# A change to a kernel

A Trainium2 kernel in Tile for eight cores. Each change is traced through the code before it is run; then its result is given, and at the end why.

## The inputs

From the reference program:

~~~python
kernel_name = 'mk_sandwich_d2_jaxref_r8_3f8e07'
~~~

The reference program's inputs, by name, type and shape, before any split over the cores:

~~~text
L0_attn_x: bfloat16 [1, 2048, 128]
L0_attn_w_qkv: bfloat16 [384, 128]
L0_attn_w_proj: bfloat16 [128, 128]
L0_attn_b_proj: bfloat16 [128]
L0_ffn_gate_w: bfloat16 [8, 128]
L0_ffn_expert_w: bfloat16 [8, 128, 128]
L1_attn_Wq: bfloat16 [128, 128]
L1_attn_bq: bfloat16 [128]
L1_attn_Wk: bfloat16 [128, 128]
L1_attn_bk: bfloat16 [128]
L1_attn_Wv: bfloat16 [128, 128]
L1_attn_bv: bfloat16 [128]
L1_attn_Wo: bfloat16 [128, 128]
L1_attn_bo: bfloat16 [128]
L1_ffn_w_router: bfloat16 [128, 8]
L1_ffn_w_gating: bfloat16 [128, 8]
L1_ffn_w_gate: bfloat16 [8, 128, 512]
L1_ffn_w_up: bfloat16 [8, 128, 512]
L1_ffn_w_down: bfloat16 [8, 512, 128]
~~~

## The kernel

This version passes the check below.

~~~python
import heapq
import numpy as np
import concourse.bass as bass
import concourse.tile as tile
from concourse import mybir
F32 = mybir.dt.float32
BF16 = mybir.dt.bfloat16
U32 = mybir.dt.uint32
I32 = mybir.dt.int32
ALU = mybir.AluOpType
ACTF = mybir.ActivationFunctionType
AX = mybir.AxisListType
GROUP = [list(range(8))]
EPS = 1e-5
SCALE = 8.0 ** -0.5
L_LO, L_HI = 1e-20, 1e30
CHUNKS = [(0, 128), (128, 64), (192, 64)]
BIG = 1e30
def input_shard_spec():
    return {}
def kernel(tc: tile.TileContext, ins: dict, outs: list) -> None:
    nc = tc.nc
    out = outs[0]
    full = {k: v[tuple(slice(None) for _ in v.shape)] for k, v in ins.items()}
    K(nc, tc, full, out).run()
def width(ap):
    n = 1
    for d in ap.shape[1:]:
        n *= d
    return n
def estimate(eng, op, args, kw):
    out = kw.get("out", args[0] if args else None)
    if out is None or not hasattr(out, "shape"):
        return 0.1
    n = width(out)
    if eng == "tensor":
        if op == "transpose":
            return out.shape[1] / 1200
        if kw["lhsT"].shape[0] <= 64 and kw["rhs"].shape[0] == 64:
            return 0.016 + n / 4000 if n <= 18 else 0.05 + n / 2000
        return 0.01 + n / 2000
    if eng == "scalar":
        return 0.055 + n / 1200
    if eng == "vector":
        if op in ("bn_stats", "tensor_reduce"):
            n = width(args[1])
        return 0.1 + n / 960 if op != "copy16" else 0.1
    if eng == "gpsimd":
        if kw.get("op") == ALU.pow:
            return 0.35 + 0.16 * n
        return 0.18 + n / (1000 if op == "memset" else 500)
    return 0.0
class Engine:
    def __init__(self, eng, name, sched):
        self.eng, self.name, self.sched = eng, name, sched
    def __getattr__(self, op):
        f = getattr(self.eng, op)
        if not callable(f) or op.startswith("remote") or op in ("partition_id", "dma_start"):
            return f
        def call(*args, **kw):
            self.sched.traced(self.name, estimate(self.name, op, args, kw))
            return f(*args, **kw)
        return call
class Core:
    def __init__(self, nc, sched):
        self.nc = nc
        for name in ("tensor", "vector", "scalar", "gpsimd"):
            setattr(self, name, Engine(getattr(nc, name), name, sched))
    def __getattr__(self, k):
        return getattr(self.nc, k)
class Threads:
    def __init__(self):
        self.heap, self.n, self.now, self.cur, self.last = [], 0, 0.0, 0.0, None
        self.low, self.lows, self.highs = False, set(), set()
        self.free = dict.fromkeys(("tensor", "vector", "scalar", "gpsimd"), 0.0)
    def traced(self, eng, cost):
        start = max(self.free[eng], self.cur + (0.15 if self.last not in (None, eng) else 0.0))
        self.cur = self.free[eng] = start + cost
        self.last = eng
    def fork(self):
        self.cur, self.last = self.now, None
    def spawn(self, gen, at=None, low=None):
        self.n += 1
        if low is not None:
            (self.lows if low else self.highs).add(self.n)
        heapq.heappush(self.heap, (self.now if at is None else at, self.n, gen))
    def run(self):
        while self.heap:
            self.now, n, gen = heapq.heappop(self.heap)
            if n in self.lows:
                due = min([t for t, m, _ in self.heap if m in self.highs], default=1e9)
                if due < self.now + 0.3:
                    heapq.heappush(self.heap, (due + 0.05, n, gen))
                    continue
            assert self.now < 1000
            self.fork()
            self.low = n in self.lows
            _a = self.nc.next_id()
            dt = next(gen, None)
            print('@@', gen.__name__, n, self.now, _a, self.nc.next_id(), ' '.join('%.2f' % v for v in self.free.values()), flush=True)
            if dt is None:
                continue
            if isinstance(dt, At):
                at = max(dt.t, self.now)
            elif dt == 0:
                at = self.now
            elif self.last is None:
                at = self.now + dt
            else:
                at = self.cur + (0.05 if self.last == "scalar" else 0.15)
            heapq.heappush(self.heap, (at, n, gen))
class At:
    def __init__(self, t):
        self.t = t
def drain(g):
    for _ in g:
        pass
class K:
    def __init__(self, nc, tc, ins, out):
        self.threads = Threads()
        self.nc, self.tc, self.ins, self.out = Core(nc, self.threads), tc, ins, out
        self.slots, self.banks, self.busy = [0.0, 0.0], [], 0
        self.exps = [0.0]
    def run(self):
        tc = self.tc
        with (
            tc.sbuf_pool(name="const", bufs=1) as self.cp,
            tc.sbuf_pool(name="work", bufs=2) as self.wp,
            tc.sbuf_pool(name="ptile", bufs=4) as self.pp,
            tc.psum_pool(name="ps_s", bufs=2) as self.ps_s,
            tc.psum_pool(name="ps_o", bufs=2) as self.ps_o,
            tc.psum_pool(name="ps_m", bufs=2) as self.ps_m,
        ):
            self.body()
    def m_tile(self, shape, dt=F32):
        return self.ps_m.tile(shape, dt, name="misc")
    def slot(self, shape, dt=F32):
        th = self.threads
        while True:
            n = sum(t <= th.now for t in self.slots)
            if n > (th.low and self.busy > 0):
                break
            yield At(min([th.now + 0.1] + [t for t in self.slots if t > th.now]))
        self.slots.pop(0)
        return self.m_tile(shape, dt)
    def bank(self):
        th = self.threads
        while True:
            for b in self.banks:
                if b[0] <= th.now:
                    self.banks.remove(b)
                    return b[1], b[1]
            if sum(t <= th.now for t in self.slots) > (th.low and self.busy > 0):
                self.slots.pop(0)
                return self.m_tile([128, 512])[:], None
            yield At(min([th.now + 0.1] + [t for t in self.slots if t > th.now]))
    def rel_bank(self, h):
        if h is None:
            self.rel()
        else:
            self.banks.append((self.threads.cur, h))
            self.banks.sort(key=lambda b: b[0])
    def rel(self):
        self.slots.append(self.threads.cur)
        self.slots.sort()
    def transpose_to(self, dst, src, eng=None):
        nc = self.nc
        n = src.shape[1]
        p = src.shape[0]
        t = self.m_tile([n, p], BF16)
        nc.tensor.transpose(t[:], src, self.ident[:p, :p])
        (eng or nc.vector).tensor_copy(dst, t[:])
    def rsqrt(self, v, name, eps=EPS):
        nc = self.nc
        p, n = v.shape[0], v.shape[1]
        r = self.wp.tile([128, n], F32, name=name)
        if eps is not None:
            ve = self.wp.tile([128, n], F32, name=name + "e")
            nc.gpsimd.tensor_scalar(ve[:p], v, eps, None, op0=ALU.add)
            v = ve[:p]
        nc.gpsimd.tensor_tensor(r[:p], v, self.mhalf[:p, 0:n], op=ALU.pow)
        return r
    def stats(self, src, tag):
        nc = self.nc
        p = src.shape[0]
        st = self.wp.tile([128, 6], F32, name="st" + tag)
        mv = self.wp.tile([128, 2], F32, name="mv" + tag)
        nc.vector.bn_stats(st[:p], src)
        nc.vector.bn_aggr(mv[:p], st[:p])
        return mv
    def col(self, name):
        return self.wp.tile([128, 1], F32, name=name)
    def cov2(self, a, b, tag):
        p = a.shape[0]
        junk = self.wp.tile([128, 128], F32, name="junk")
        c = self.col("cov" + tag)
        self.nc.vector.scalar_tensor_tensor(junk[:p], a, 2.0 / 128, b, op0=ALU.mult, op1=ALU.mult, accum_out=c[:p])
        return c
    def var_sum(self, va, ra, c2, vb, tag):
        nc = self.nc
        p = va.shape[0]
        t, v = self.col("vs" + tag), self.col("vt" + tag)
        nc.vector.tensor_scalar(t[:p], va, ra, c2, op0=ALU.mult, op1=ALU.add)
        nc.vector.tensor_scalar(v[:p], t[:p], ra, vb, op0=ALU.mult, op1=ALU.add)
        return v
    def body(self):
        nc, tc, ins, cp, wp = self.nc, self.tc, self.ins, self.cp, self.wp
        x = ins["L0_attn_x"]
        nc.scalar.preload_act_table_set("exp_and_others")
        xall = cp.tile([128, 16, 128], BF16, name="xall")
        xsrc = x[0].rearrange("(p t) c -> p t c", t=16)
        wqkv0 = cp.tile([128, 3, 128], BF16, name="wqkv0")
        groups = [(0, 2), (2, 2), (4, 4), (8, 4), (12, 4)]
        nc.sync.dma_start(out=xall[:, 0:2, :], in_=xsrc[:, 0:2, :])
        nc.sync.dma_start(out=wqkv0[:], in_=ins["L0_attn_w_qkv"].rearrange("(a p) c -> p a c", a=3))
        pid = nc.scalar.partition_id()
        xo = cp.tile([128, 2, 128], BF16, name="xo")
        xv = x[0].rearrange("(h i r) ch -> i h r ch", h=2, r=8)
        nc.scalar.dma_start(out=xo[:, 0, :], in_=xv[:, 0, bass.ds(pid, 1), :].rearrange("i r ch -> i (r ch)"))
        for t0, n in groups[1:]:
            nc.sync.dma_start(out=xall[:, t0:t0 + n, :], in_=xsrc[:, t0:t0 + n, :])
        nc.scalar.dma_start(out=xo[:, 1, :], in_=xv[:, 1, bass.ds(pid, 1), :].rearrange("i r ch -> i (r ch)"))
        tab = np.zeros((8, 128, 16), np.float32)
        kr, ki = np.divmod(np.arange(128), 16)
        for r in range(8):
            tab[r] = (8 * ki + kr)[:, None] <= (8 * np.arange(16) + r)[None, :]
        dtab = nc.inline_tensor(tab, name="dmask_tab")
        dm32 = cp.tile([128, 16], F32, name="dm32")
        nc.scalar.dma_start(out=dm32[:], in_=dtab[bass.ds(pid, 1), :, :])
        rtab = np.zeros((8, 128, 8), np.float32)
        for r in range(8):
            rtab[r] = np.where(np.arange(8) <= r, 0.0, -BIG)[None, :]
        rtab = nc.inline_tensor(rtab, name="rmask_tab")
        self.rm32 = cp.tile([128, 8], F32, name="rm32")
        nc.scalar.dma_start(out=self.rm32[:], in_=rtab[bass.ds(pid, 1), :, :])
        ones = cp.tile([128, 512], BF16, name="ones")
        nc.vector.memset(ones[:, 0:256], 1.0)
        nc.vector.memset(ones[:, 256:512], 1.0)
        self.ones = ones
        self.ident = cp.tile([128, 128], BF16, name="ident")
        nc.gpsimd.affine_select(out=self.ident[:], in_=ones[:, 0:128], pattern=[[-1, 128]], compare_op=ALU.is_equal,
                                fill=0.0, base=0, channel_multiplier=1)
        self.mhalf = cp.tile([128, 4], F32, name="mhalf")
        nc.vector.memset(self.mhalf[:], -0.5)
        hm8 = cp.tile([128, 16], BF16, name="hm8")
        nc.gpsimd.affine_select(out=hm8[:], in_=ones[:, 0:16], pattern=[[-8, 16]], compare_op=ALU.is_ge,
                                fill=0.0, base=0, channel_multiplier=1)
        nc.gpsimd.affine_select(out=hm8[:], in_=hm8[:], pattern=[[8, 16]], compare_op=ALU.is_ge,
                                fill=0.0, base=7, channel_multiplier=-1)
        nc.gpsimd.tensor_tensor(hm8[:, 0:8], hm8[:, 0:8], hm8[:, 8:16], op=ALU.add)
        hm = cp.tile([128, 8, 128], BF16, name="hmask")
        nc.scalar.copy(hm[:], hm8[:, 0:8].unsqueeze(2).broadcast_to([128, 8, 128]))
        self.hmask = hm
        def transposed(src, name, act=False):
            n = src.shape[0]
            t = yield from self.slot([128, n], BF16)
            nc.tensor.transpose(t[:], src, self.ident[:n, :n])
            yield 0.45
            d = cp.tile([128, n], BF16, name=name)
            (nc.scalar.copy if act else nc.vector.tensor_copy)(d[:], t[:])
            self.rel()
            self.wt[name] = d
            yield 0.15
        def layer(tag, **kw):
            return dict(tag=tag, kT=cp.tile([128, 2048], BF16, name=f"kT{tag}"),
                        v=cp.tile([128, 16, 16, 9], BF16, name=f"v{tag}"),
                        qm=[cp.tile([128, 8, n], BF16, name=f"qm{tag}{c}") for c, (_, n) in enumerate(CHUNKS)], **kw)
        L0 = self.L0 = layer("0", wqT="wqT0", wkT="wkT0", wvT="wvT0", kb=None, qb=None)
        L1 = self.L1 = layer("1", wqT="wqT1", wkT="wkT1", wvT="wvT1", kb=None, qb=None)
        self.wt = {}
        self.ready = {}
        nc.scalar.copy(L0["v"][:, :, :, 8:9], ones[:, 0:256].rearrange("p (a b c) -> p a b c", a=16, c=1))
        xoT = cp.tile([128, 2, 128], BF16, name="xoT")
        def own(h, cs):
            xn = wp.tile([128, 128], BF16, name="xn")
            mv = self.stats(xo[:, h, :], "q")
            r = self.rsqrt(mv[:, 1:2], "rsq")
            yield 1.4
            nc.vector.tensor_scalar(xn[:], xo[:, h, :], mv[:, 0:1], r[:], op0=ALU.subtract, op1=ALU.mult)
            yield 0.35
            t = yield from self.slot([128, 128], BF16)
            nc.tensor.transpose(t[:], xn[:], self.ident[:])
            yield 0.25
            nc.vector.tensor_copy(xoT[:, h, :], t[:])
            self.rel()
            yield 0.25
            for c in cs:
                t0, n = CHUNKS[c]
                yield from self.make_q(L0, xoT[:, h, t0 - 128 * h:t0 - 128 * h + n], c, pool=(h == 1))
        def group(t0, n, early):
            mv = wp.tile([128, 4, 2], F32, name="mvx")
            st = wp.tile([128, 4, 6], F32, name="stx")
            for i in range(n):
                nc.vector.bn_stats(st[:, i], xall[:, t0 + i, :])
            for i in range(n):
                nc.vector.bn_aggr(mv[:, i, :], st[:, i])
            r = self.rsqrt(mv[:, 0:n, 1], "rsx")
            yield 0.42 * n + 1.0
            xh = wp.tile([128, 4, 128], BF16, name="xh")
            for i in range(n):
                nc.vector.tensor_scalar(xh[:, i], xall[:, t0 + i, :], mv[:, i, 0:1], r[:, i:i + 1],
                                        op0=ALU.subtract, op1=ALU.mult)
            yield 0.22 * n + (0.15 if early else 0.5)
            tp = yield from self.slot([128, n, 128], BF16)
            for i in range(n):
                nc.tensor.transpose(tp[:, i, :], xh[:, i], self.ident[:])
            yield 0.08 * n + 0.2
            xT = wp.tile([128, 4, 128], BF16, name="xT")
            (nc.scalar.copy if early else nc.vector.tensor_copy)(xT[:, 0:n], tp[:])
            self.rel()
            yield 0.08 * n + (0.2 if early else 0.4)
            yield from self.make_kv(L0, xT[:, 0:n].rearrange("p a b -> p (a b)"), [xT[:, i, :] for i in range(n)],
                                    t0, early)
        def load_w(name, shape, src, eng=None):
            t = cp.tile(shape, BF16, name=name)
            (eng or nc.sync).dma_start(out=t[:], in_=src)
            return t
        xoc = [xo[:, 0, :]]
        for c in (1, 2):
            t = cp.tile([64, 128], BF16, name=f"xo{c}")
            nc.sync.dma_start(out=t[:], in_=xo[64 * c - 64:64 * c, 1, :])
            xoc.append(t[:])
        self.xo = xoc
        wp0 = load_w("wp0", [128, 128], ins["L0_attn_w_proj"])
        bp0 = load_w("bp0", [1, 128], ins["L0_attn_b_proj"].unsqueeze(0))
        gw = load_w("gw", [8, 128], ins["L0_ffn_gate_w"])
        w1 = {k: load_w("w1" + k, [128, 128], ins["L1_attn_W" + k]) for k in "qkvo"}
        ew = load_w("ew", [128, 8, 128], ins["L0_ffn_expert_w"].rearrange("e f h -> f e h"))
        bo = load_w("bo", [1, 128], ins["L1_attn_bo"].unsqueeze(0))
        bcol = {}
        for k in "qk":
            t = cp.tile([128, 1], BF16, name="bcol" + k)
            nc.sync.dma_start(out=t[:], in_=ins["L1_attn_b" + k].unsqueeze(1))
            bcol[k] = t
        bv = load_w("bv", [128, 1], ins["L1_attn_bv"].unsqueeze(1))
        wrg = cp.tile([128, 2, 8], BF16, name="wrg")
        nc.sync.dma_start(out=wrg[:, 0, :], in_=ins["L1_ffn_w_router"])
        nc.sync.dma_start(out=wrg[:, 1, :], in_=ins["L1_ffn_w_gating"])
        wg = load_w("wg", [128, 8, 512], ins["L1_ffn_w_gate"].rearrange("e h f -> h e f"))
        wu = load_w("wu", [128, 8, 512], ins["L1_ffn_w_up"].rearrange("e h f -> h e f"))
        wd = load_w("wd", [128, 8, 4, 128], ins["L1_ffn_w_down"].rearrange("e (t p) h -> p e t h", p=128))
        self.w = dict(bp0=bp0, wrg=wrg, wg=wg, wu=wu, wd=wd)
        def proj(src, name):
            while name not in self.perm:
                yield 0.3
            perm = self.perm[name]
            yield from transposed(src, name)
            r = {1: [self.wt[name]], 2: []}
            for a in range(2):
                d = cp.tile([64, 128], BF16, name=f"{name}h{a}")
                t = yield from self.slot([64, 128], BF16)
                nc.tensor.transpose(t[:], perm[:, a].rearrange("o p d -> o (p d)"), self.ident[:])
                yield 0.4
                nc.vector.tensor_copy(d[:], t[:])
                self.rel()
                yield 0.2
                r[2].append(d)
            self.wt[name] = r
        self.perm = {}
        def fills():
            self.rl = cp.tile([128, 6, 16], F32, name="rl")
            nc.gpsimd.memset(self.rl[:], 1.0)
            self.neg = cp.tile([128, 2], F32, name="neg")
            nc.gpsimd.memset(self.neg[:, 0:1], -1.0)
            nc.gpsimd.memset(self.neg[:, 1:2], -10.0)
            self.ident32 = cp.tile([128, 128], F32, name="ident32")
            nc.gpsimd.tensor_copy(self.ident32[:], self.ident[:])
            yield 1.0
            iota8 = cp.tile([128, 8], F32, name="iota8")
            nc.gpsimd.iota(iota8[:], pattern=[[1, 8]], base=0, channel_multiplier=0,
                           allow_small_or_imprecise_dtypes=True)
            self.iota8 = iota8
            self.pz = {}
            for n in (128, 64):
                for j in range(n // 16):
                    t = cp.tile([128, 16, n], BF16, name=f"pz{n}_{j}")
                    if j:
                        nc.gpsimd.memset(t[:, :, 0:16 * j], 0.0)
                        yield 0.4 * j
                    self.pz[n, j] = t
            nc.gpsimd.memset(L1["v"][:, :, :, 8:9], 1.0)
            yield 1.5
            self.dmask = cp.tile([128, 16], BF16, name="dmask")
            nc.gpsimd.tensor_copy(self.dmask[:], dm32[:])
            for k in "qk":
                t32 = cp.tile([128, 1], F32, name="bcol32" + k)
                nc.gpsimd.tensor_copy(t32[:], bcol[k][:])
                L1[k + "b"] = t32
            for k, src in (("wpT", wp0), ("woT", w1["o"])):
                perm = cp.tile([128, 2, 8, 8], BF16, name="perm" + k)
                nc.gpsimd.tensor_copy(perm[:], src[:].rearrange("o (p a d) -> o a p d", a=2, d=8))
                self.perm[k] = perm
        def prep():
            yield 0.5
            yield from proj(wp0[:], "wpT")
            yield from transposed(gw[:], "gwT")
            ewT = cp.tile([128, 8, 128], BF16, name="ewT")
            for e in range(0, 8, 4):
                t = yield from self.slot([128, 4, 128], BF16)
                for i in range(4):
                    nc.tensor.transpose(t[:, i, :], ew[:, e + i, :], self.ident[:])
                yield 0.7
                nc.vector.tensor_copy(ewT[:, e:e + 4, :], t[:])
                self.rel()
                yield 0.4
            self.wt["ewT"] = ewT
            yield from transposed(w1["q"][:], "wqT1")
            yield from transposed(w1["k"][:], "wkT1")
            yield from transposed(w1["v"][:], "wvT1")
            yield from proj(w1["o"][:], "woT")
            bps = yield from self.slot([1, 128])
            nc.tensor.matmul(bps[:], lhsT=bv[:], rhs=self.wt["woT"][1][0][:], start=True, stop=True)
            yield 0.4
            bo1 = cp.tile([1, 128], BF16, name="bo1")
            nc.vector.tensor_add(bo1[:], bps[:], bo[:])
            self.rel()
            self.w["bo1"] = bo1
        self.xoc, self.vxe, self.mx = [None] * 3, [None] * 3, [None] * 3
        def center(c):
            n = CHUNKS[c][1]
            st = wp.tile([128, 6], F32, name="sto")
            mv = cp.tile([128, 2], F32, name=f"mvo{c}")
            nc.vector.bn_stats(st[:n], xoc[c])
            nc.vector.bn_aggr(mv[:n], st[:n])
            yield 0.6
            xc = cp.tile([128, 128], F32, name=f"xoc{c}")
            nc.vector.tensor_scalar(xc[:n], xoc[c], mv[:n, 0:1], None, op0=ALU.subtract)
            ve = cp.tile([128, 1], F32, name=f"vxe{c}")
            nc.vector.tensor_scalar(ve[:n], mv[:n, 1:2], EPS, None, op0=ALU.add)
            self.xoc[c], self.vxe[c], self.mx[c] = xc, ve, mv[:n, 0:1]
            yield 0.4
        def chain(*gens):
            for g in gens:
                yield from g
        self.every = [cp.tile([128, 8, n], BF16, name=f"every{c}") for c, (_, n) in enumerate(CHUNKS)]
        self.x2 = [None] * 3
        E = mybir.EngineType
        with tc.manual_schedule(engines={E.PE, E.Activation, E.DVE, E.Pool}):
            th = self.threads; th.nc = nc
            th.spawn(chain(transposed(wqkv0[:, 1, :], "wkT0", True), transposed(wqkv0[:, 0, :], "wqT0", True),
                           transposed(wqkv0[:, 2, :], "wvT0", act=True)), 2.9)
            th.spawn(own(0, [0]), 3.7)
            for (t0, n), at in zip(groups, (2.4, 5.0, 8.5, 14.0, 20.0)):
                th.spawn(group(t0, n, t0 == 0), at)
            th.spawn(chain(own(1, [1, 2]), center(0), center(1), center(2)), 24.0)
            th.spawn(fills(), 6.0)
            th.spawn(prep(), 25.0)
            th.spawn(self.stream(), 5.0)
            th.run()
            rv = self.flag_value()
        with tc.If(rv > 0, preferred_fallthrough_block=False):
            self.safe()
    def safe(self):
        L0, L1 = self.L0, self.L1
        self.threads.now, self.slots = float("inf"), [0.0, 0.0]
        self.banks, self.threads.low = [], False
        self.causal_bias()
        for c in range(3):
            keys = [(k, None) for k in range(16)]
            drain(self.att(L0, c, keys, shift=self.true_max(L0, c, keys)))
            drain(self.mid(c))
        for c in range(3):
            drain(self.att(L1, c, self.keys1(c), shift=self.true_max(L1, c, self.keys1(c))))
            drain(self.tail(c))
    def keys1(self, c):
        t0, n = CHUNKS[c]
        return [(k, None) for k in range(t0 // 16)] + [(t0 // 16 + j, j) for j in range(n // 16)]
    def causal_bias(self):
        nc, cp = self.nc, self.cp
        st = cp.tile([128, 8, 8, 16], BF16, name="cb")
        eq = cp.tile([128, 8, 8, 16], BF16, name="cbe")
        nc.gpsimd.memset(st[:], 0.0)
        nc.gpsimd.affine_select(out=st[:], in_=st[:], pattern=[[-16, 8], [0, 8], [-1, 16]], compare_op=ALU.is_ge,
                                fill=-BIG, base=0, channel_multiplier=1)
        nc.gpsimd.memset(eq[:], 1.0)
        nc.gpsimd.affine_select(out=eq[:], in_=eq[:], pattern=[[-16, 8], [0, 8], [-1, 16]], compare_op=ALU.is_equal,
                                fill=0.0, base=0, channel_multiplier=1)
        for j in range(8):
            nc.vector.tensor_tensor(eq[:, j], eq[:, j], self.rm32[:].unsqueeze(2).broadcast_to([128, 8, 16]),
                                    op=ALU.mult)
            nc.vector.tensor_tensor(st[:, j], st[:, j], eq[:, j], op=ALU.add)
        self.cb = st
    def true_max(self, L, c, keys):
        nc, wp = self.nc, self.wp
        n = CHUNKS[c][1]
        nm = wp.tile([128, 16], F32, name="tm")
        nc.vector.memset(nm[:n], -BIG)
        for i in range(0, len(keys), 4):
            part = keys[i:i + 4]
            k0 = part[0][0]
            for h in range(16):
                p = slice(64 * (h // 8), 64 * (h // 8) + 64)
                s = self.m_tile([128, 4, 128])
                nc.tensor.matmul(s[:n].rearrange("p b k -> p (b k)"), lhsT=L["qm"][c][p, h % 8, :],
                                 rhs=L["kT"][p, 128 * k0:128 * k0 + 512], start=True, stop=True)
                src = s[:n]
                if part[0][1] is not None:
                    j0 = part[0][1]
                    sb = self.cp.tile([128, 4, 128], F32, name="tmb")
                    nc.vector.tensor_tensor(sb[:n], s[:n], self.cb[:n, j0:j0 + 4].rearrange("p j r i -> p j (r i)"),
                                            op=ALU.add)
                    src = sb[:n]
                m1 = wp.tile([128, 1], F32, name="tm1")
                nc.vector.tensor_reduce(m1[:n], src, axis=AX.XY, op=ALU.max)
                nc.vector.tensor_tensor(nm[:n, h:h + 1], nm[:n, h:h + 1], m1[:n], op=ALU.max)
        nb = wp.tile([128, 16], BF16, name="tmn")
        nc.vector.tensor_scalar(nb[:n], nm[:n], -1.0, None, op0=ALU.mult)
        t = self.m_tile([16, n], BF16)
        nc.tensor.transpose(t[:], nb[:n], self.ident[:n, :n])
        mT = wp.tile([16, n], BF16, name=f"tmT{n}")
        nc.vector.tensor_copy(mT[:], t[:])
        row = self.cp.tile([1, 16, n], BF16, name=f"tmrow{n}")
        for h in range(16):
            nc.sync.dma_start(out=row[:, h, :], in_=mT[h:h + 1, :])
        return row[:]
    def make_q(self, L, xT, c, pool=False):
        nc = self.nc
        n = CHUNKS[c][1]
        q = yield from self.slot([128, n])
        nc.tensor.matmul(q[:], lhsT=self.wt[L["wqT"]][:], rhs=xT, start=True, stop=True)
        yield 0.4
        qs = self.wp.tile([128, n], BF16, name=f"qs{n}")
        if L["qb"] is None:
            nc.vector.tensor_copy(qs[:], q[:])
        else:
            nc.vector.tensor_scalar(qs[:], q[:], L["qb"][:], None, op0=ALU.add)
        self.rel()
        if pool:
            yield 0.4
        (nc.gpsimd if pool else nc.vector).tensor_tensor(
            L["qm"][c][:], self.hmask[:, :, 0:n], qs[:].unsqueeze(1).broadcast_to([128, 8, n]), op=ALU.mult)
        self.ready["q", L["tag"], c] = self.threads.cur + 0.1
    def make_kv(self, L, kmov, vst, k0, early=False):
        nc = self.nc
        n = len(vst)
        k = yield from self.slot([128, 128 * n])
        nc.tensor.matmul(k[:], lhsT=self.wt[L["wkT"]][:], rhs=kmov, start=True, stop=True)
        yield 0.25 + 0.1 * n
        dst = L["kT"][:, 128 * k0:128 * (k0 + n)]
        if L["kb"] is None:
            (nc.scalar.copy if early else nc.vector.tensor_copy)(dst, k[:])
        else:
            nc.vector.tensor_scalar(dst, k[:], L["kb"][:], None, op0=ALU.add)
        self.rel()
        tk = self.threads.cur + 0.1
        yield 0
        v = yield from self.slot([128, n, 128])
        for i in range(n):
            nc.tensor.matmul(v[:, i, :], lhsT=vst[i], rhs=self.wt[L["wvT"]][:], start=True, stop=True)
        for b in range(n):
            self.ready["k", L["tag"], k0 + b] = tk
        yield 0.26 * n + 0.2
        self.rel()
        (nc.scalar.copy if early else nc.vector.tensor_copy)(L["v"][:, k0:k0 + n, :, 0:8], v[:].rearrange("p a (h d) -> p a h d", d=8))
    def kv_from(self, L, c):
        nc = self.nc
        t0, n = CHUNKS[c]
        J = n // 16
        eb = self.cp.tile([128, J, 8, 16], BF16, name=f"eb{n}")
        nc.vector.tensor_copy(eb[:].rearrange("p j r c -> p r j c"),
                              self.every[c][:].rearrange("p r (j c) -> p r j c", c=16))
        yield 0.5
        for g in range(J // 4):
            kmov = eb[:, 4 * g:4 * g + 4].rearrange("p j r c -> p (j r c)")
            vst = [eb[:, 4 * g + i].rearrange("p r c -> p (r c)") for i in range(4)]
            yield from self.make_kv(L, kmov, vst, t0 // 16 + 4 * g)
            yield 0.5
    def stream(self):
        L0, L1 = self.L0, self.L1
        full0 = [(k, None) for k in range(16)]
        pend = []
        for L, c in ((L0, 0), (L0, 1), (L0, 2), (L1, 0), (L1, 1), (L1, 2)):
            yield from self.att(L, c, full0 if L is L0 else self.keys1(c), pend)
        while pend:
            pend.pop(0)()
            yield 0
        for i in (-2, -1):
            t = self.ps_s.tile([128, 2, 512], F32, name="s")
            self.banks += [(self.exps[i], t[:, b, :]) for b in range(2)]
    def att(self, L, c, keys, pend=None, shift=None):
        nc = self.nc
        n = CHUNKS[c][1]
        qm = L["qm"][c]
        q = 128 // n
        nu = 2 // q
        hb = 8 // nu
        units = [(kb, j, u) for kb, j in keys for u in range(nu)]
        alone = pend is None
        if alone:
            pend = []
        box = []
        def pv(m, pt, kb, u):
            def go():
                if not box:
                    box.extend(self.ps_o.tile([128, 512], F32, name="o")[:, 0:144].rearrange(
                        "p (h d) -> p h d", d=9 * q) for _ in range(2))
                last = m == len(units) - 1
                for b in range(2):
                    for i in range(0, hb, q):
                        h = 8 * b + hb * u + i
                        for r in range(2):
                            p = slice(64 * r, 64 * r + 64)
                            nc.tensor.matmul(box[r][:, h // q, :],
                                             lhsT=pt[p, b, i:i + q, :].rearrange("p h q -> p (h q)"),
                                             rhs=L["v"][p, kb, h:h + q, :].rearrange("p h d -> p (h d)"),
                                             start=(m == 0 and b == 0 and i == 0),
                                             stop=(last and b == 1 and i + q == hb), skip_group_check=True)
                if last:
                    self.o = tuple(box)
                    if not alone:
                        self.threads.spawn(self.mid(c) if L is self.L0 else self.tail(c),
                                       self.threads.cur + 0.2, L is self.L1 and c < 2)
            return go
        mask, th = None, self.threads
        for m, (kb, j, u) in enumerate(units):
            while not alone:
                at = [self.ready.get(k) for k in (("q", L["tag"], c), ("k", L["tag"], kb))]
                if None not in at and max(at) <= th.now:
                    break
                yield At(th.now + 0.1 if None in at else max(at))
            s = self.ps_s.tile([128, 2, 512], F32, name="s")
            c0 = 16 * (j or 0)
            w = n - c0
            for b in range(2):
                p = slice(64 * b, 64 * b + 64)
                nc.tensor.matmul(s[:, b, 0:hb * w], lhsT=L["kT"][p, 128 * kb:128 * kb + 128],
                                 rhs=qm[p, hb * u:hb * u + hb, c0:n], start=True, stop=shift is None)
            if shift:
                for b in range(2):
                    nc.tensor.matmul(s[:, b, 0:hb * w], lhsT=self.ones[0:1, 0:128],
                                     rhs=shift[:, 8 * b + hb * u:8 * b + hb * u + hb, c0:n], start=False, stop=True)
            if mask:
                cur = th.cur, th.last
                th.fork()
                mask()
                mask = None
                th.cur, th.last = cur
            if j is None:
                pt = self.pp.tile([128, 1024], BF16, name="pt")
                nc.scalar.activation(pt[:], s[:].rearrange("p u n -> p (u n)"), ACTF.Exp, scale=SCALE)
                pt = pt[:].rearrange("p (b h q) -> p b h q", b=2, q=n)
            else:
                pt = self.pz[n, j][:].rearrange("p (b h) q -> p b h q", b=2)[:, :, hb * u:hb * u + hb, :]
                nc.scalar.activation(pt[:, :, :, c0:n], s[:, :, 0:hb * w].rearrange("p b (h w) -> p b h w", w=w),
                                     ACTF.Exp, scale=SCALE)
                def mask(pt=pt, c0=c0):
                    dg = pt[:, :, :, c0:c0 + 16]
                    nc.vector.tensor_tensor(
                        dg, dg, self.dmask[:].unsqueeze(1).unsqueeze(1).broadcast_to([128, 2, hb, 16]), op=ALU.mult)
                if m == len(units) - 1:
                    mask()
                    mask = None
            self.exps.append(th.cur)
            th.fork()
            pend.append(pv(m, pt, kb, u))
            while len(pend) > (2 if j is None else 3):
                pend.pop(0)()
            yield At(self.exps[-2])
        while alone and pend:
            pend.pop(0)()
    def attn_out(self, c, wname, brow, layer, box):
        nc, wp = self.nc, self.wp
        n = CHUNKS[c][1]
        o = self.o
        tag = f"{layer}"
        q = 128 // n
        H = 16 // q
        rl = self.rl[:, 3 * layer + c, 0:H]
        os = wp.tile([128, H, 9 * q], F32, name=f"os{n}" + tag)
        nc.vector.tensor_copy(os[:], o[0])
        nc.vector.tensor_tensor(os[:], os[:], o[1], op=ALU.add)
        on = wp.tile([128, H, 8], BF16, name=f"on{n}" + tag)
        for b in range(q):
            r = slice(b * n, b * n + n)
            nc.vector.reciprocal(rl[r], os[r, :, 9 * b + 8])
        for b in range(q):
            r = slice(b * n, b * n + n)
            nc.vector.tensor_tensor(on[r], os[r, :, 9 * b:9 * b + 8], rl[r].unsqueeze(2).broadcast_to([n, H, 8]),
                                    op=ALU.mult)
        if layer and c == 2 and self.threads.now < float("inf"):
            for i in range(2):
                t = self.ps_o.tile([128, 512], F32, name="o")
                self.banks.append((self.threads.cur + 0.1, t[:]))
        yield 1.3
        onT = wp.tile([8 * H, 128], BF16, name=f"onT{n}" + tag)
        t = yield from self.slot([8 * H, 128], BF16)
        nc.tensor.transpose(t[:], on[:].rearrange("p h d -> p (h d)"), self.ident[:])
        yield 0.35
        nc.vector.tensor_copy(onT[:], t[:])
        self.rel()
        yield 0.3
        y = yield from self.slot([n, 128])
        for b in range(q):
            nc.tensor.matmul(y[:], lhsT=onT[:, b * n:b * n + n], rhs=self.wt[wname][q][b][:], start=(b == 0), stop=False)
        nc.tensor.matmul(y[:], lhsT=self.ones[0:1, 0:n], rhs=brow[:], start=False, stop=True)
        box.append(y)
        yield 0.4
    def tp(self, dst, src):
        t = yield from self.slot([src.shape[1], src.shape[0]], BF16)
        self.nc.tensor.transpose(t[:], src, self.ident[:src.shape[0], :src.shape[0]])
        yield 0.35
        self.nc.vector.tensor_copy(dst, t[:])
        self.rel()
        yield 0.25
    def picks(self, wt, n, xT, tag, box):
        nc = self.nc
        xe = self.cp.tile([128, 8, n], BF16, name=f"xe{n}" + tag)
        step = 512 // n
        wbs = []
        for b in range(0, 8, step):
            wb = yield from self.slot([128, step, n])
            for e in range(step):
                nc.tensor.matmul(wb[:, e, :], lhsT=wt[:n, b + e:b + e + 1].broadcast_to([n, 128]),
                                 rhs=self.ident[:n, :n], start=True, stop=True)
            yield 0.6
            nc.vector.tensor_tensor(xe[:, b:b + step, :], wb[:], xT[:].unsqueeze(1).broadcast_to([128, step, n]),
                                    op=ALU.mult)
            self.rel()
        yield 0.7
        box.append(xe)
    def mid(self, c):
        nc, wp, tc = self.nc, self.wp, self.tc
        n = CHUNKS[c][1]
        self.busy += 1
        box = []
        yield from self.attn_out(c, "wpT", self.w["bp0"], 0, box)
        y = box.pop()
        mv = self.stats(y[:], "ma")
        r = self.rsqrt(mv[:n, 1:2], "rsma")
        c2 = self.cov2(y[:], self.xoc[c][:n], "ma")
        yield 1.4
        t = wp.tile([128, 128], F32, name="m_t0")
        nc.vector.tensor_scalar(t[:n], y[:], mv[:n, 0:1], r[:n], op0=ALU.subtract, op1=ALU.mult)
        self.rel()
        xb = wp.tile([128, 128], BF16, name="m_xb")
        nc.vector.tensor_tensor(xb[:n], t[:n], self.xoc[c][:n], op=ALU.add)
        yield 0.6
        xT = wp.tile([128, n], BF16, name=f"m_xT{n}")
        yield from self.tp(xT[:], xb[:n])
        gp = yield from self.slot([n, 8])
        nc.tensor.matmul(gp[:], lhsT=xT[:], rhs=self.wt["gwT"][:], start=True, stop=True)
        yield 0.3
        gs = wp.tile([128, 8], F32, name="gs")
        nc.vector.tensor_copy(gs[:n], gp[:])
        self.rel()
        mx = wp.tile([128, 8], F32, name="mx")
        nc.vector.max(mx[:n], gs[:n])
        ix = wp.tile([128, 8], U32, name="ix")
        nc.vector.max_index(ix[:n], mx[:n], gs[:n])
        ixf = wp.tile([128, 1], F32, name="ixf")
        nc.vector.tensor_copy(ixf[:n], ix[:n, 0:1])
        oh = wp.tile([128, 8], BF16, name="oh")
        nc.vector.tensor_scalar(oh[:n], self.iota8[:n], ixf[:n], None, op0=ALU.is_equal)
        yield 1.0
        xc = wp.tile([128, 128], F32, name="m_xc")
        nc.vector.tensor_tensor(xc[:n], t[:n], self.xoc[c][:n], op=ALU.add)
        v1 = self.var_sum(mv[:n, 1:2], r[:n], c2[:n], self.vxe[c][:n], "m1")
        w1 = self.col("w1")
        nc.vector.tensor_scalar(w1[:n], v1[:n], EPS, None, op0=ALU.mult)
        yield from self.picks(oh, n, xT, "m", box)
        xe = box.pop()
        z = yield from self.slot([n, 128])
        nc.tensor.matmul(z[:], lhsT=xT[:], rhs=self.ident[:], start=True, stop=False)
        for e in range(8):
            nc.tensor.matmul(z[:], lhsT=xe[:, e, :], rhs=self.wt["ewT"][:, e, :], start=False, stop=(e == 7))
        yield 1.0
        mz = self.stats(z[:], "mc")
        rc = self.rsqrt(mz[:n, 1:2], "rsmc", w1[:n])
        c2 = self.cov2(z[:], xc[:n], "mc")
        yield 1.4
        v2 = self.var_sum(mz[:n, 1:2], rc[:n], c2[:n], v1[:n], "m2")
        rd = self.rsqrt(v2[:n], "rsmd", None)
        t2 = wp.tile([128, 128], F32, name="m_t2")
        nc.vector.tensor_scalar(t2[:n], z[:], mz[:n, 0:1], rc[:n], op0=ALU.subtract, op1=ALU.mult)
        self.rel()
        x2 = self.cp.tile([128, 128], F32, name=f"x2{c}")
        nc.vector.tensor_add(x2[:n], t2[:n], xc[:n])
        v2k = self.cp.tile([128, 1], F32, name=f"v2{c}")
        nc.gpsimd.tensor_copy(v2k[:n], v2[:n])
        self.x2[c] = (x2, v2k)
        yield 1.3
        xh3 = wp.tile([128, 128], BF16, name="m_xh3")
        nc.vector.tensor_scalar(xh3[:n], x2[:n], rd[:n], None, op0=ALU.mult)
        yield 0.3
        x3T = wp.tile([128, n], BF16, name=f"x3T{n}")
        yield from self.tp(x3T[:], xh3[:n])
        self.gather(self.every[c], x3T, "R p f -> S p R f")
        at = self.threads.now + 1.7
        yield from self.make_q(self.L1, x3T[:], c)
        yield At(at)
        yield from self.kv_from(self.L1, c)
        self.busy -= 1
    def gather(self, every, mine, pat):
        tc = self.tc
        with tc.collective(replica_groups=GROUP, shared_outs=[every[:]], sems=1) as cc:
            (recv,) = cc.sems
            inc = cc.remote_dma_broadcast_einops(every[:], mine[:], remote_sem=recv, repeat=pat)
            cc.wait_inc(recv, inc, acquire=[every[:]])
    def flag(self):
        nc, cp = self.nc, self.cp
        le = cp.tile([128, 96], F32, name="le")
        good = cp.tile([128, 96], F32, name="good")
        rl = self.rl[:].rearrange("p a b -> p (a b)")
        nc.vector.tensor_scalar(le[:], rl, 1.0 / L_LO, None, op0=ALU.is_le)
        nc.vector.scalar_tensor_tensor(good[:], rl, 1.0 / L_HI, le[:], op0=ALU.is_ge, op1=ALU.mult)
        f = cp.tile([128, 1], F32, name="flag1")
        nc.vector.tensor_reduce(f[:], good[:], axis=AX.X, op=ALU.min)
        self.flag8 = cp.tile([128, 8, 1], F32, name="flag8")
        self.gather(self.flag8, f, "R p f -> S p R f")
    def flag_value(self):
        nc, cp = self.nc, self.cp
        mn = cp.tile([128, 1], F32, name="flagm")
        nc.vector.tensor_reduce(mn[:], self.flag8[:].rearrange("p r f -> p (r f)"), axis=AX.X, op=ALU.min)
        bd = cp.tile([128, 1], BF16, name="flagb")
        nc.vector.tensor_scalar(bd[:], mn[:], 0.5, None, op0=ALU.is_lt)
        cnt = self.m_tile([1, 1])
        nc.tensor.matmul(cnt[:], lhsT=bd[:], rhs=self.ones[:, 0:1], start=True, stop=True)
        fl = cp.tile([1, 1], I32, name="flagi")
        nc.vector.tensor_copy(fl[:], cnt[:])
        return nc.values_load(fl[:], min_val=0, max_val=128)
    def tail(self, c):
        nc, wp, w = self.nc, self.wp, self.w
        n = CHUNKS[c][1]
        end = c == 2
        self.busy += end
        x2, v2 = self.x2[c]
        box = []
        yield from self.attn_out(c, "woT", w["bo1"], 1, box)
        y = box.pop()
        mv = self.stats(y[:], "ta")
        r = self.rsqrt(mv[:n, 1:2], "rsta")
        c2 = self.cov2(y[:], x2[:n], "ta")
        yield 1.4
        v3 = self.var_sum(mv[:n, 1:2], r[:n], c2[:n], v2[:n], "t3")
        rb = self.rsqrt(v3[:n], "rstb", None)
        t = wp.tile([128, 128], F32, name="t_t0")
        nc.vector.tensor_scalar(t[:n], y[:], mv[:n, 0:1], r[:n], op0=ALU.subtract, op1=ALU.mult)
        self.rel()
        x3 = wp.tile([128, 128], F32, name="t_x3")
        nc.vector.tensor_add(x3[:n], t[:n], x2[:n])
        if end:
            self.flag()
        yield 1.3
        xh = wp.tile([128, 128], BF16, name="t_xh")
        nc.vector.tensor_scalar(xh[:n], x3[:n], rb[:n], None, op0=ALU.mult)
        yield 0.3
        xT = wp.tile([128, n], BF16, name=f"t_xT{n}")
        yield from self.tp(xT[:], xh[:n])
        x3m = self.cp.tile([128, 128], F32, name=f"t_x3m{c}")
        nc.gpsimd.tensor_scalar(x3m[:n], x3[:n], self.mx[c], None, op0=ALU.add)
        rp = yield from self.slot([n, 2, 8])
        nc.tensor.matmul(rp[:].rearrange("p a e -> p (a e)"), lhsT=xT[:], rhs=w["wrg"][:], start=True, stop=True)
        st = dict(cw=None, acc=None, left=8, xe=None, done=0)
        nw = 3 if end else 2
        for i in range(nw):
            if self.threads.now < float("inf"):
                self.threads.spawn(self.expert(c, i, range(i, 8, nw), xT, st), self.threads.cur + 0.1, not end)
        yield 0.3
        nm = wp.tile([128, 2], F32, name="nm")
        nc.vector.tensor_reduce(nm[:n], rp[:], axis=AX.X, op=ALU.max)
        nms = wp.tile([128, 2], F32, name="nms")
        nc.vector.tensor_tensor(nms[:n], nm[:n], self.neg[:n], op=ALU.mult)
        yield 0.4
        er = wp.tile([128, 2, 8], F32, name="er")
        ss = wp.tile([128, 2], F32, name="ss")
        for i, sc in ((0, 1.0), (1, 10.0)):
            nc.scalar.activation(er[:n, i, :], rp[:, i, :], ACTF.Exp, bias=nms[:n, i:i + 1], scale=sc,
                                 accum_out=ss[:n, i:i + 1])
        self.rel()
        yield 0.1
        cw = wp.tile([128, 8], F32, name=f"cw{c}")
        cs, sp, den, w3 = self.col("cs"), self.col("sp"), self.col("den"), self.col(f"w3{c}")
        if c:
            cwb = wp.tile([128, 8], BF16, name="cwb")
            nc.vector.tensor_tensor(cwb[:n], er[:n, 0, :], er[:n, 1, :], op=ALU.mult)
        nc.vector.scalar_tensor_tensor(cw[:n], er[:n, 0, :], 1.0, er[:n, 1, :], op0=ALU.mult, op1=ALU.mult,
                                       accum_out=cs[:n])
        nc.vector.tensor_scalar(sp[:n], ss[:n, 0:1], ss[:n, 1:2], 1e-9, op0=ALU.mult, op1=ALU.mult)
        nc.vector.tensor_add(den[:n], cs[:n], sp[:n])
        nc.vector.tensor_scalar(w3[:n], den[:n], den[:n], 4 * EPS, op0=ALU.mult, op1=ALU.mult)
        st["cw"] = cw
        if c:
            yield 0.1
            yield from self.picks(cwb, n, xT, "t", box)
            st["xe"] = box.pop()
        if self.threads.now == float("inf"):
            for i in range(nw):
                yield from self.expert(c, i, range(i, 8, nw), xT, st)
        while st["left"]:
            yield 0.1
        yield At(st["end"] + 0.1)
        acc = st["acc"]
        if c:
            y32 = wp.tile([128, n], F32, name="y32")
            nc.vector.tensor_copy(y32[:], acc)
            self.rel_bank(st["bank"])
            yield 0.2
            acc, h = yield from self.bank()
            acc = acc[:n, 0:128]
            nc.tensor.transpose(acc, y32[:], self.ident32[:])
            yield 0.2
        ma = self.stats(acc, "tc")
        r = self.rsqrt(ma[:n, 1:2], "rstc", w3[:n])
        yield 1.4
        t2 = wp.tile([128, 128], F32, name="t_t2")
        nc.vector.tensor_scalar(t2[:n], acc, ma[:n, 0:1], r[:n], op0=ALU.subtract, op1=ALU.mult)
        if c:
            self.rel_bank(h)
        fin = wp.tile([n, 128], BF16, name=f"fin{n}")
        nc.vector.tensor_add(fin[:], t2[:n], x3m[:n])
        yield 0.3
        eo = self.cp.tile([n, 8, 128], BF16, name=f"eo{c}")
        self.gather(eo, fin, "R p f -> S p R f")
        ov = self.out[:, :, :][0].rearrange("(i r) ch -> i (r ch)", r=8)
        t0 = CHUNKS[c][0]
        nc.sync.dma_start(out=ov[t0:t0 + n], in_=eo[:].rearrange("p r c -> p (r c)"))
    def expert(self, c, w, mine, xT, st):
        nc, cp, W = self.nc, self.cp, self.w
        n = CHUNKS[c][1]
        per = 256 // n
        tag = f"{c}{w}"
        for e in mine:
            hts = []
            for f0 in range(0, 4, per):
                gu, h = yield from self.bank()
                gu = gu.rearrange("p (a b) -> p a b", a=2)
                for i in range(per):
                    nc.tensor.matmul(gu[:, 0, n * i:n * i + n], lhsT=W["wg"][:, e, 128 * (f0 + i):128 * (f0 + i) + 128],
                                     rhs=xT[:], start=True, stop=True)
                while c and st["xe"] is None:
                    yield 0.1
                for i in range(per):
                    nc.tensor.matmul(gu[:, 1, n * i:n * i + n], lhsT=W["wu"][:, e, 128 * (f0 + i):128 * (f0 + i) + 128],
                                     rhs=st["xe"][:, e, :] if c else xT[:], start=True, stop=True)
                yield 0.1
                th = cp.tile([128, 256], BF16, name="th" + tag)
                nc.scalar.activation(th[:], gu[:, 0, :], ACTF.Tanh, scale=0.5)
                u = gu[:, 1, :]
                if c:
                    us = cp.tile([128, 256], BF16, name="us" + tag)
                    nc.scalar.copy(us[:], u)
                    u = us[:]
                yield 0.1
                gg = cp.tile([128, 256], BF16, name="gg" + tag)
                nc.vector.scalar_tensor_tensor(gg[:], th[:], 1.0, gu[:, 0, :], op0=ALU.add, op1=ALU.mult)
                hT = cp.tile([128, 256], BF16, name=f"hT{f0}" + tag)
                if c:
                    self.rel_bank(h)
                (nc.gpsimd if c == 1 else nc.vector).tensor_tensor(hT[:], gg[:], u, op=ALU.mult)
                if not c:
                    self.rel_bank(h)
                hts += [hT[:, n * i:n * i + n] for i in range(per)]
                yield 0.1
            if c:
                if st["acc"] is None:
                    st["acc"], st["bank"] = yield from self.bank()
                    st["acc"] = st["acc"][:, 0:n]
                for f in range(4):
                    st["done"] += 1
                    nc.tensor.matmul(st["acc"], lhsT=W["wd"][:, e, f, :], rhs=hts[f], start=(st["done"] == 1),
                                     stop=(st["done"] == 32))
                st["left"] -= 1
                st["end"] = self.threads.cur
                yield 0
                continue
            ye, h = yield from self.bank()
            ye = ye[:n, 0:128]
            for f in range(4):
                nc.tensor.matmul(ye, lhsT=hts[f], rhs=W["wd"][:, e, f, :], start=(f == 0), stop=(f == 3))
            yield 0.1
            while st["cw"] is None:
                yield 0.1
            cw = st["cw"]
            acc = self.wp.tile([128, 128], F32, name=f"t_acc{c}")
            if st["acc"] is None:
                nc.vector.tensor_scalar(acc[:n], ye, cw[:n, e:e + 1], None, op0=ALU.mult)
            else:
                nc.vector.scalar_tensor_tensor(acc[:n], ye, cw[:n, e:e + 1], st["acc"], op0=ALU.mult, op1=ALU.add)
            st["acc"] = acc[:n]
            self.rel_bank(h)
            st["left"] -= 1
            st["end"] = self.threads.cur
~~~

## The check

Each version is built for the chip and then run in the instruction-level simulator with its race detector on. The run must end, and the outputs must be finite and agree with the reference within bounds. A version can fail by a data race, a semaphore race, a deadlock, NaN or inf, wrong values, a read of memory that it has not written, or a refusal by the build. The simulator fills memory that was never written with NaN and refuses most reads of bytes that still belong to an earlier tile. Tile gives a tile its slot at its first write; tiles of one tag take their slots in the order in which the code first writes them, while other ready work may be reordered; a deadlock over slots is found when the kernel is built. The race detector takes semaphore waits and drains, with what follows from them, as order. Queue order serves between TensorE's matmuls and transposes, except in the row-tile case below; on another engine it does not order a compute instruction's write after an earlier compute instruction's read, whatever the distance. It also counts as data races, when nothing orders them, two engines on one PSUM bank and 32-partition quadrant, reads included; two matmuls from different row tiles of one tiling mode into one bank and quadrant; and two Pool instructions in which different Q7 cores both read or both write the same 16 partitions, the cores being counted from each operand's start partition. A wait on an engine's compute instruction covers its earlier compute instructions. Most reads of SBUF or PSUM bytes last written under another tensor's name are refused, padding included.

## Change 1, to the kernel above

~~~diff
--- before.py
+++ after.py
@@ -72,6 +72,7 @@
     def __init__(self):
         self.heap, self.n, self.now, self.cur, self.last = [], 0, 0.0, 0.0, None
         self.low, self.lows, self.highs = False, set(), set()
+        self.waits = {}
         self.free = dict.fromkeys(("tensor", "vector", "scalar", "gpsimd"), 0.0)
     def traced(self, eng, cost):
         start = max(self.free[eng], self.cur + (0.15 if self.last not in (None, eng) else 0.0))
@@ -89,9 +90,11 @@
             self.now, n, gen = heapq.heappop(self.heap)
             if n in self.lows:
                 due = min([t for t, m, _ in self.heap if m in self.highs], default=1e9)
-                if due < self.now + 0.3:
+                if due < self.now + 0.3 and self.waits.get(n, 0) < 3:
+                    self.waits[n] = self.waits.get(n, 0) + 1
                     heapq.heappush(self.heap, (due + 0.05, n, gen))
                     continue
+                self.waits[n] = 0
             assert self.now < 1000
             self.fork()
             self.low = n in self.lows
@@ -851,10 +854,10 @@
         rp = yield from self.slot([n, 2, 8])
         nc.tensor.matmul(rp[:].rearrange("p a e -> p (a e)"), lhsT=xT[:], rhs=w["wrg"][:], start=True, stop=True)
         st = dict(cw=None, acc=None, left=8, xe=None, done=0)
-        nw = 3 if end else 2
+        nw = 3 if c else 2
         for i in range(nw):
             if self.threads.now < float("inf"):
-                self.threads.spawn(self.expert(c, i, range(i, 8, nw), xT, st), self.threads.cur + 0.1, not end)
+                self.threads.spawn(self.expert(c, i, range(i, 8, nw), xT, st), self.threads.cur + 0.1, None if c else True)
         yield 0.3
         nm = wp.tile([128, 2], F32, name="nm")
         nc.vector.tensor_reduce(nm[:n], rp[:], axis=AX.X, op=ALU.max)
@@ -922,13 +925,15 @@
         for e in mine:
             hts = []
             for f0 in range(0, 4, per):
+                while c and st["xe"] is None and len(self.banks) < 3:
+                    yield 0.2
                 gu, h = yield from self.bank()
                 gu = gu.rearrange("p (a b) -> p a b", a=2)
                 for i in range(per):
                     nc.tensor.matmul(gu[:, 0, n * i:n * i + n], lhsT=W["wg"][:, e, 128 * (f0 + i):128 * (f0 + i) + 128],
                                      rhs=xT[:], start=True, stop=True)
                 while c and st["xe"] is None:
-                    yield 0.1
+                    yield 0.2
                 for i in range(per):
                     nc.tensor.matmul(gu[:, 1, n * i:n * i + n], lhsT=W["wu"][:, e, 128 * (f0 + i):128 * (f0 + i) + 128],
                                      rhs=st["xe"][:, e, :] if c else xT[:], start=True, stop=True)
~~~

### Trace

1. The diff, hunk by hunk.
(a) `Threads.__init__` adds a Python dict `waits`; no chip object.
(b) `Threads.run`: a thread in `lows` is deferred only while `waits.get(n, 0) < 3`; the count is zeroed when it runs. This alters trace order only.
(c) `tail`: `nw = 3 if c else 2`, so chunk 1 gets a third worker. The spawn flag becomes `None if c else True`. New tags for c=1, w=2 are `th12`, `us12`, `gg12`, `hT012` in the `const` pool.
(d) `expert`: a guard before `self.bank()` for c=1,2 while `xe` is None and `len(self.banks) < 3`; the second poll goes from 0.1 to 0.2. These touch the bookkeeping of `ps_m` slots and of handed-over `ps_s`/`ps_o` banks.

2. Hunk (b). Can a low thread now be dropped or looped for ever? First trip: due is within 0.3, waits becomes 1, pushed to due+0.05. Second and third: 2, 3. Fourth: the test is false, `self.waits[n] = 0`, and the generator runs. The thread is never lost. Previously the number of deferrals was unbounded, so the change only lets low threads run sooner. Thread numbers `n` are unique per spawn and survive re-pushes, so the dict key is stable.

3. Hunk (c), the flag. `spawn` does `if low is not None: (self.lows if low else self.highs).add(self.n)`. With None the thread is in neither set. Chunk 2 experts leave `highs`, chunk 1 experts leave `lows`. `th.low = n in self.lows` is False for both, so in `bank()` the test `sum(t <= th.now ...) > (th.low and self.busy > 0)` becomes `> False`: one free slot is enough. Chunk 1 workers can therefore take the last `ps_m` slot. This matters to the tail that feeds them, taken up in step 6.

4. Worker split. `range(i, 8, 3)` gives 0,3,6 / 1,4,7 / 2,5: eight experts, each once. `st["left"]` starts at 8 and falls by one per expert, and `st["done"]` ends at 32, which meets `stop=(st["done"] == 32)`. Accumulation order changes, not the set of terms. For n=64, `per` is 4, so `f0` takes only 0 and `hts` has four slices of `hT`, columns 0..255. Indices stay inside [128, 256].

5. New tags and space. Four tiles of [128,256] BF16 are 512 bytes each, 2 KiB per partition. The large `const` items are visible: wg, wu, wd 8 KiB each, twelve `pz` tiles at 8·4 + 4·2 = 40 KiB, kT 8, v 9, qm 8; the whole is below about 208 KiB. Names: `hT0`+`12` equals no other, as c=0 gives `hT000`, `hT200` and so on. With bufs=1, is any tile still needed when its successor is written? `th12` is read by `gg`, `us12` and `gg12` by `hT`, and `hT012` by four matmuls, all traced before the worker moves to the next e. The readers precede the next first write in the trace, so each slot comes free.

6. Hunk (d). Does the guard end? It ends when `st["xe"]` is set by `picks`, or when three entries stand in `banks`. `picks` for n=64 has step 8, hence one trip and one slot. During the stream `banks` is empty, since it is filled only after the last `att`, so chunk 1 workers hold nothing while `xe` is None. `rp` is released by `self.rel()` before `picks`, so the tail is not starved by its own workers.

7. Can a worker pass the guard and still take a slot? `len(self.banks)` counts entries whose time is in the future, whereas `bank()` tests `b[0] <= th.now`. With three entries all in the future, the fall-through pops a `ps_m` slot and the worker holds it in `while c and st["xe"] is None`. If tail(1) is low and `busy > 0`, `slot()` then demands two free, and a single such holder would bring the loop to `assert self.now < 1000`. At the stream end the entries are two at `exps[-2]` and two at `exps[-1]`. The stream resumed at or after `exps[-2]`, so at least two are usable; two workers can take them (4 then 3 entries), and the third sees 2 and waits. Later releases carry `threads.cur`, slightly ahead of now. For the failure, tail(1) must also still be before `picks` once tail(2) has begun, although attention of chunk 2 has 16 units of up to about 0.9 each in between. Possible, but narrow.

8. The accumulator. `if st["acc"] is None: st["acc"], st["bank"] = yield from self.bank()`. If worker A yields inside `bank()` and worker B reaches the same test, B later overwrites `st["acc"]`; its matmuls then run with `start=False` on a bank never started, and A's terms are lost. Three chunk 1 workers raise this chance. By hand, during the stream with two slots: A and B take them, C waits. A's slot is released after `gg` at time t and C takes it. B releases near t+0.37. A's `hT` on GpSimd is estimated at 0.18 + 256/500 = 0.69, so A asks near t+1.0 and B, serialised on the same engine, near t+1.7. C's slot returns near t+1.4 at the earliest. Unless chunk 0 workers snatch both, A has its bank before B asks. Whether they do depends on the whole estimated timeline, which cannot be summed by hand.

9. A slot held long by acc: is the other enough? `ps_m` has two buffers and the lists count at most two live. If acc sits in one, all else passes through the other. Low users with `busy > 0` need both, but chunk 0 workers can use `banks` by then, and tail(1)'s `picks` is over before its acc exists. After acc, tail(1) copies to `y32`, releases, and asks again.

10. Two-buffer `work` tags across tails. `t_xT64` has two live users, tails 1 and 2. `mvtc` lives about 1.3 and `rstc` less; three tails ending inside that window would put a third write of `mvtc` on VectorE ahead of the first's last read, and the build would find a cycle. Chunk 0 starts a full attention earlier, and its deferral is now bounded. Three coinciding ends are not shown.

11. Engine legality and ordering. The changed chunk 1 work uses the same operations: `hT` on GpSimd reads `gg` and `us`, both SBUF, which agrees with the Trainium skill's PSUM page that GpSimd cannot touch PSUM. Every write and read goes through tiles, so the semaphores follow the new order. acc has its bank to itself, so the first matmul's `start` clears no other group's bits.

12. Safe path. `expert` is run there after `st["xe"]` is set, so the guard is skipped; three workers run one after the other, and acc takes one slot while `gu` uses the other.

13. Weighing. Nothing fails on every schedule. The possible faults are the doubled accumulator of step 8 (F), the slot held through the length-versus-time gap of step 7, and the three-tail overlap of step 10 (D). The riskiest new access is the third chunk 1 worker's matmul into `st["acc"]`; it is closed if A has its bank before B or C asks, which step 8 finds likely but does not settle, with the guard on `xe` keeping slots free for `picks` but for the gap of step 7. A pass is forecast, with moderate doubt.

Verdict before the run: it passes the check (chance of passing: 64 in 100).

### Result

The version deadlocked.

~~~text
concourse.bass_interp.DeadlockException: Deadlock detected!
Tile xe64t_5629 (needed by I-5708, InstTensorTensor from kernel.py::62) is waiting for a slot of tag 'xe64t' (without tag= or offset=, a tile's tag is its name) of pool 'const' (bufs=1); all of that tag's slots are held by xe64t_5561.
If the tiles on a line above must be live at the same time, raise bufs= for their tag or give some of them another tag.
Core 0, ins I-5756, InstTensorScalarPtr from kernel.py::62 deadlocked waiting for instruction I-5708, InstTensorTensor from kernel.py::62 to start in instruction I-5756
Core 0, ins I-5859, InstMatmult from kernel.py::62 deadlocked waiting for instruction I-5756, InstTensorScalarPtr from kernel.py::62 to complete in instruction I-5859
Core 0, ins I-5862, InstMatmult from kernel.py::62 deadlocked waiting for instruction I-5
~~~

## Trying a fix

The message names one tag of `const`, `xe64t`, with one buffer. `picks` builds it as `f"xe{n}" + tag`; tails 1 and 2 both have n = 64 and pass "t", so both `xe` tiles want one slot. `xe64t_5561` holds it until the last `wu` matmul of its chunk's experts. `I-5708`, the multiply in the other chunk's `picks`, needs it; `I-5756` stands behind `I-5708`, and the matmul `I-5859` waits for `I-5756`. The rest is cut; likely it leads back to a pending reader of `xe64t_5561`. The change let the two lifetimes overlap; which of its lines did so is not shown. Both tiles must be live together, so each chunk needs its own tag. `cw`, `w3` and `t_x3m` already have one, and `t_xT64` has two buffers.

~~~diff
--- before.py
+++ after.py
@@ -885,5 +885,5 @@
         if c:
             yield 0.1
-            yield from self.picks(cwb, n, xT, "t", box)
+            yield from self.picks(cwb, n, xT, f"t{c}", box)
             st["xe"] = box.pop()
         if self.threads.now == float("inf"):
~~~

Tails 1 and 2 write `xe64t1` and `xe64t2`, so neither multiply waits for the other chunk's experts. The added tile takes 8 · 64 · 2 = 1024 bytes per partition, which the pool can spare. Tile names do not enter the estimated timeline, so the trace order stays as it was and its Python loop ends again. What may still be hidden is a doubled `st["acc"]` or three live `mvtc` and `rstc` tiles. A pass is the likelier result. Chance of passing: 77 in 100.

The patched version passed the check.

The run confirms that separate tags for the two `xe` tiles clear the deadlock and that no second fault shows under this check; the patched version was not run on a chip. It does not show which line of the change made the lifetimes overlap. The patch cures the fault, adds no order and gives up 1024 bytes per partition. `mid` shares `xe64m` between chunks 1 and 2 in the same way.

## Why change 1 failed

The deciding rule, stated by the message, is that tiles of one tag, which without `tag=` or `offset=` is their name, share that tag's `bufs` slots in their pool. The passing kernel has the same shared name, and no line there forbids the overlap. Likely its estimated timetable, with chunk 1's workers low and chunk 2's high, kept one chunk's readers ahead of the other's `picks`. The change alters deferral, worker count and polling, and so that order.

On a chip. The build stops while the instructions are being ordered, so no program exists and nothing reaches a chip.

The trace in hindsight. Step 5 went wrong by scope. It asked whether a `bufs=1` tile is still needed when its successor is written, but only for the four new tags. Step 10 looked for tags shared across tails, but only in `work`. Neither visited `name=f"xe{n}" + tag`, although steps 6, 7 and 9 discussed `picks` for its PSUM slots. Step 13's list of possible faults is therefore incomplete, and its forecast of a pass was wrong.

It was assumed that the old order of the two chunks' experts would survive. Evaluating the name for c = 1 and c = 2 gives one tag twice, with eight experts reading each tile. After hunk (c) neither chunk's workers stand in `highs` or `lows`, so nothing printed keeps one set ahead of the other tail's `picks`. The exact overlap depends on the timetable, but the exposed slot was visible.

The lines behind the hazards of steps 7 and 8 remain in the patched version, which passed. Whether they bite on another timetable was not run.

To carry over. When a change alters the priority, number or polling of traced threads, evaluate every tile name, old tags included, that more of those threads can hold live at once than its pool has buffers. Then check whether code, and not just estimated time, traces the last reader of the tile that holds the slot before the first write that needs it. A reader traced later deadlocks if it must itself wait for that write, directly or through queue order.
